# A change to a kernel

A Trainium2 kernel in raw Bass. Each change is traced through the code before it is run; then its result is given, and at the end why.

## The inputs

The reference program's inputs, by name, type and shape:

~~~text
L0_attn_inp: float32 [4, 2048, 512]
L0_attn_W_in: float32 [512, 2048]
L0_attn_conv_w: float32 [4, 1, 1024]
L0_attn_conv_b: float32 [1024]
L0_attn_W_x: float32 [1024, 32]
L0_attn_W_dt: float32 [1024, 1024]
L0_attn_b_dt: float32 [1024]
L0_attn_W_out: float32 [1024, 512]
L0_attn_A: float32 [1024, 16]
L0_attn_D: float32 [1024]
L0_ffn_W_r: float32 [512, 512]
L0_ffn_W_k: float32 [512, 512]
L0_ffn_W_v: float32 [512, 512]
L0_ffn_mu_r: float32 [512]
L0_ffn_mu_k: float32 [512]
~~~

## The kernel

This version passes the check below. Parts that the changes do not touch are left out, as marked.

~~~python
from contextlib import ExitStack
import concourse.bass as bass
from concourse import mybir
F32 = mybir.dt.float32
F32R = mybir.dt.float32r
ALU = mybir.AluOpType
ACT = mybir.ActivationFunctionType
P = 128
BATCH, SEQ, DM = 4, 2048, 512
DI, DS, KC = 1024, 16, 4
EPS = 1e-5
NB = DM // P
ND = DI // P
PAD_L, PAD_R = 1, 2
FT = 512
FJ = FT // P
FC = SEQ // FT
NX = FC
T = 256
TJ = T // P
TH = T + PAD_L + PAD_R
MC = SEQ // T
SG = 4
NG = DS // SG
NU = NG * ND
NH = 8
NM = 2
NL = 4
NA = 2
NP = 4
ROW = SEQ + PAD_L + PAD_R
TAIL = T + TH
def ffn_phase(nc, name, x_in, w_r, w_k, w_v, mu_r, mu_k, out, hT_pad=None):
    mixer = hT_pad is not None
    x_v = x_in.rearrange("b (c j p) d -> (b c) p j d", c=FC, p=P)
    out_v = out.rearrange("b (c j p) d -> (b c) p j d", c=FC, p=P)
    with ExitStack() as ctx:
        def sb(n, shape, dt=F32):
            return ctx.enter_context(nc.sbuf_tensor(f"{name}_{n}", shape, dt))
        def sem(n):
            return ctx.enter_context(nc.semaphore(f"{name}_{n}"))
# ... lines 42 to 44 left out
        mu = sb("mu", [P, 2, NB])
        half = sb("half", [P, FJ])
        x = sb("x", [P, NX, FJ, DM])
        stats = sb("stats", [P, FJ, 6])
        mv = sb("mv", [P, 2, FJ, 2])
        ve = sb("ve", [P, 2, FJ])
        rstd = sb("rstd", [P, 2, FJ])
        mark = sb("mark", [P, 1])
        hx = sb("hx", [P, FJ, DM])
        xhT = sb("xhT", [P, 2, NB, FT + 1])
        dsh = sb("dsh", [P, NB, FT])
        mix = sb("mix", [P, NB, FT])
        xr_hi = sb("xr_hi", [P, NB, FT], F32R)
        xr_lo = sb("xr_lo", [P, NB, FT], F32R)
        xk_hi = sb("xk_hi", [P, NB, FT], F32R)
        xk_lo = sb("xk_lo", [P, NB, FT], F32R)
        ka = sb("ka", [P, NB, FT])
        ka_hi = sb("ka_hi", [P, NB, FT], F32R)
        ka_lo = sb("ka_lo", [P, NB, FT], F32R)
        rt = sb("rt", [P, FJ, DM])
        h2 = sb("h2", [P, FJ, DM]) if mixer else None
        h2T = sb("h2T", [P, NB, TAIL]) if mixer else None
        zpad = h2T
        w_nat = (rt, ka, dsh)
        ps_kr = [ctx.enter_context(nc.psum_tensor(f"{name}_ps_kr{n}", [P, 512], F32)) for n in range(2)]
        ps_v = [ctx.enter_context(nc.psum_tensor(f"{name}_ps_v{n}", [P, 512], F32)) for n in range(FJ)]
        ps_t = [ctx.enter_context(nc.psum_tensor(f"{name}_ps_t{n}", [P, 512], F32)) for n in range(2)]
        s_id = sem("ident_made")
        s_w = sem("weights_loaded")
        s_x = [sem(f"x_loaded{n}") for n in range(NX)]
        s_wt = sem("weight_transposed")
        s_wh = sem("weight_high_ready")
        s_wc = sem("weight_split")
        s_st = sem("ln_chain")
        s_ve = sem("variance_ready")
        s_rs = sem("rstd_ready")
        s_hx = sem("hx_ready")
        s_t = sem("transposed")
        s_tc = sem("xhT_ready")
        s_prev = sem("prev_column_ready")
        s_dsh = sem("dsh_ready")
        s_mk = sem("xk_mixed")
# ... lines 87 to 100 left out
        s_t2 = sem("h2_transposed")
        s_t2c = sem("h2T_ready")
        s_pad = sem("pad_zeroed")
        s_out = sem("out_stored")
        s_ht = sem("hT_stored")
        block = ctx.enter_context(nc.Block())
        def over_chunks(eng, prologue, body):
            if prologue:
                prologue()
            with eng.Fori(0, BATCH - 1) as b:
                for c in range(FC):
                    body(b, c, FC * b + c, 0)
            for c in range(FC):
                body(BATCH - 1, c, FC * (BATCH - 1) + c, FC - c)
        def norms_before_2(i, left):
            return 2 * i + 3 - {1: 2, 2: 1}.get(left, 0)
        @block.sync
        def _(sp):
            for n, w in enumerate((w_r, w_k, w_v)):
                sp.dma_start(w_nat[n][:, :, :], w.rearrange("(o p) c -> p o c", p=P)).then_inc(s_w, 16)
            for n, m in enumerate((mu_r, mu_k)):
                sp.dma_start(mu[:, n, :], m.rearrange("(o p) -> p o", p=P),
                             allow_slow_non_contiguous=True).then_inc(s_w, 16)
            for c in range(NX):
                sp.dma_start(x[:, c], x_v[c]).then_inc(s_x[c], 16)
            if mixer:
                sp.wait_ge(s_pad, 1)
                for b in range(BATCH):
                    sp.dma_start(hT_pad[:, :, b * ROW:b * ROW + PAD_L], zpad[:, :, 0:PAD_L],
                                 allow_slow_non_contiguous=True).then_inc(s_ht, 16)
                    sp.dma_start(hT_pad[:, :, (b + 1) * ROW - PAD_R:(b + 1) * ROW], zpad[:, :, 0:PAD_R]).then_inc(s_ht, 16)
                sp.dma_start(hT_pad[:, :, BATCH * ROW:], zpad[:, :, :]).then_inc(s_ht, 16)
            pads = (2 * BATCH + 1) * 16 if mixer else 0
            def body(b, c, i, left):
                sp.wait_ge(s_xs if mixer else s_x1, i + 1)
                sp.dma_start(out_v[i], x[:, c]).then_inc(s_out, 16)
                if left == 0:
                    sp.wait_ge(s_out, 16 * (i + 1))
                    sp.dma_start(x[:, c], x_v[i + NX]).then_inc(s_x[c], 16)
                if mixer:
                    sp.wait_ge(s_t2c, NB * (i + 1))
                    sp.dma_start(hT_pad[:, :, bass.ds(ROW * b + PAD_L + c * FT, FT)], h2T[:, :, 0:FT]).then_inc(s_ht, 16)
            over_chunks(sp, None, body)
            sp.wait_ge(s_out, 16 * BATCH * FC)
            if mixer:
                sp.wait_ge(s_ht, pads + 16 * BATCH * FC)
        @block.gpsimd
        def _(pool):
            nc.gpsimd.memset(ident[:, :], 0.0).then_inc(s_id, 1)
            nc.gpsimd.memset(half[:, :], -0.5).then_inc(s_id, 1)
            pool.wait_ge(s_id, 2)
            nc.gpsimd.affine_select(out=ident[:, :], in_=ident[:, :], compare_op=ALU.not_equal, fill=1.0,
                                    base=0, pattern=[[-1, P]], channel_multiplier=1).then_inc(s_id, 1)
            if mixer:
                nc.gpsimd.memset(zpad[:, :, :], 0.0).then_inc(s_pad, 1)
            def power(which, k):
                pool.wait_ge(s_ve, k + 1)
                nc.gpsimd.tensor_tensor(rstd[:, which], ve[:, which], half[:, :], ALU.pow).then_inc(s_rs, 1)
            def shift(i, slot):
                pool.wait_ge(s_tc, NB * (i + 1))
                pool.wait_ge(s_prev, i + 1)
                if not (isinstance(i, int) and i == 0):
                    pool.wait_ge(s_xr, i)
                nc.gpsimd.tensor_tensor(dsh[:, :, :], xhT[:, slot, :, 1:FT + 1], xhT[:, slot, :, 0:FT],
                                        ALU.subtract).then_inc(s_dsh, 1)
            def prologue():
                power(0, 0)
                shift(0, 0)
                power(0, 1)
                shift(1, 1)
                power(0, 2)
            def body(b, c, i, left):
                if left == 0 or left > 2:
                    shift(i + 2, c % 2)
                if mixer:
                    power(1, norms_before_2(i, left))
                    pool.wait_ge(s_h2, FJ * (i + 1))
                    nc.gpsimd.tensor_tensor(x[:, c], x[:, c], h2[:, :, :], ALU.add).then_inc(s_xs, 1)
                if left == 0 or left > 3:
                    power(0, norms_before_2(i, left) + 1 if mixer else i + 3)
            over_chunks(pool, prologue, body)
        @block.scalar
        def _(act):
            def copy_weights():
                for g in range(3 * NB):
                    act.wait_ge(s_wt, g + 1)
                    nc.scalar.activation(w_hi[:, g // NB, g % NB, :], ps_t[g % 2][:, :], ACT.Copy).then_inc(s_wh, 1)
            def copy_xhT(i, slot, seq_start):
                if not (isinstance(i, int) and i < 2):
                    act.wait_ge(s_xr, i - 1)
                if seq_start:
                    nc.scalar.activation(xhT[:, slot, :, 0], ident[:, 0:NB], ACT.Copy, scale=0.0).then_inc(s_prev, 1)
                else:
                    act.wait_ge(s_tc, NB * i)
                    nc.scalar.activation(xhT[:, slot, :, 0], xhT[:, 1 - slot, :, FT], ACT.Copy).then_inc(s_prev, 1)
                for f in range(NB):
                    act.wait_ge(s_t, NB * i + f + 1)
                    nc.scalar.activation(xhT[:, slot, f, 1:FT + 1], ps_t[f % 2][:, :], ACT.Copy).then_inc(s_tc, 1)
            def high_xk(i):
                if not (isinstance(i, int) and i == 0):
                    act.wait_ge(s_kr, 2 * NB * i - NB)
                act.wait_ge(s_mk, NB * (i + 1))
                nc.scalar.activation(xk_hi[:, :, :], mix[:, :, :], ACT.Copy).then_inc(s_hi, 1)
            def high_xr(i):
                if not (isinstance(i, int) and i == 0):
                    act.wait_ge(s_kr, 2 * NB * i)
                act.wait_ge(s_mr, NB * (i + 1))
                nc.scalar.activation(xr_hi[:, :, :], mix[:, :, :], ACT.Copy).then_inc(s_hi, 1)
            def copy_k(i):
                for d in range(NB):
                    act.wait_ge(s_kr, 2 * NB * i + d + 1)
                    nc.scalar.activation(ka[:, d, :], ps_kr[d % 2][:, :], ACT.Relu).then_inc(s_kre, 1)
                    act.wait_ge(s_kre, 2 * NB * i + d + 1)
                    nc.scalar.activation(ka[:, d, :], ka[:, d, :], ACT.Square).then_inc(s_sq, 1)
                    act.wait_ge(s_sq, NB * i + d + 1)
                    nc.scalar.activation(ka_hi[:, d, :], ka[:, d, :], ACT.Copy).then_inc(s_relu, 1)
            def copy_r(i, tiles):
                if not (isinstance(i, int) and i == 0):
                    act.wait_ge(s_x1, i)
                for j in tiles:
                    act.wait_ge(s_kr, 2 * NB * i + NB + j + 1)
                    nc.scalar.activation(rt[:, j, :], ps_kr[j % 2][:, :], ACT.Tanh, scale=0.5).then_inc(s_kre, 1)
            def prologue():
                act.wait_ge(s_id, 3)
                copy_weights()
                copy_xhT(0, 0, True)
                high_xk(0)
                high_xr(0)
                copy_k(0)
                copy_xhT(1, 1, False)
                high_xk(1)
                copy_r(0, range(FJ))
                high_xr(1)
            def body(b, c, i, left):
                if left == 0 or left > 2:
                    copy_xhT(i + 2, c % 2, c + 2 == FC)
                if left == 0 or left > 1:
                    copy_k(i + 1)
                if left == 0 or left > 1:
                    copy_r(i + 1, range(2))
                if left == 0 or left > 2:
                    high_xk(i + 2)
                if left == 0 or left > 1:
                    copy_r(i + 1, range(2, FJ))
# ... lines 245 to 253 left out
        def _(dve):
            V = nc.vector
            def norm(which, src, dst, k, done, before):
# ... lines 257 to 267 left out
                for j in range(FJ):
                    V.tensor_scalar(dst[:, j, :], src[:, j, :], mv[:, which, j, 0:1], rstd[:, which, j:j + 1],
                                    ALU.subtract, ALU.mult).then_inc(done, 1)
            def norm1(i, slot, k, nth):
                dve.wait_ge(s_x[slot], 16 * nth)
                def free():
                    if not (isinstance(i, int) and i == 0):
                        dve.wait_ge(s_t, NB * i)
                norm(0, x[:, slot], hx, k, s_hx, free)
            def mixed(i, slot, n, lo, hi, done, low):
                dve.wait_ge(s_dsh, i + 1)
                if n == 0:
                    dve.wait_ge(s_xk, i + 1)
                elif not (isinstance(i, int) and i == 0):
                    dve.wait_ge(s_xr, i)
                for f in range(NB):
                    V.scalar_tensor_tensor(out=mix[:, f, :], in0=dsh[:, f, :], scalar=mu[:, n, f:f + 1],
                                           in1=xhT[:, slot, f, 0:FT], op0=ALU.mult, op1=ALU.add).then_inc(done, 1)
                dve.wait_ge(s_hi, 2 * i + 2 - n)
                V.tensor_tensor(lo[:, :, :], mix[:, :, :], hi[:, :, :].bitcast(F32), ALU.subtract).then_inc(low, 1)
            def mixed_k(i, slot):
                mixed(i, slot, 1, xk_lo, xk_hi, s_mk, s_xk)
            def mixed_r(i, slot):
                mixed(i, slot, 0, xr_lo, xr_hi, s_mr, s_xr)
            def split_k(i):
                for d in range(NB):
                    dve.wait_ge(s_relu, NB * i + d + 1)
                    V.tensor_tensor(ka_lo[:, d, :], ka[:, d, :], ka_hi[:, d, :].bitcast(F32),
                                    ALU.subtract).then_inc(s_ka, 1)
            dve.wait_ge(s_w, 5 * 16)
            for g in range(3 * NB):
                dve.wait_ge(s_wh, g + 1)
                V.tensor_tensor(w_lo[:, g // NB, g % NB, :], ps_t[g % 2][:, :],
                                w_hi[:, g // NB, g % NB, :].bitcast(F32), ALU.subtract).then_inc(s_wc, 1)
            norm1(0, 0, 0, 1)
            mixed_k(0, 0)
            mixed_r(0, 0)
            norm1(1, 1, 1, 1)
            split_k(0)
            mixed_k(1, 1)
            norm1(2, 2, 2, 1)
            mixed_r(1, 1)
            def body(b, c, i, left):
                for j in range(FJ):
                    dve.wait_ge(s_v, FJ * i + j + 1)
                    dve.wait_ge(s_kre, 2 * NB * i + NB + j + 1)
                    V.scalar_tensor_tensor(out=rt[:, j, :], in0=rt[:, j, :], scalar=1.0, in1=ps_v[j][:, :],
                                           op0=ALU.add, op1=ALU.mult).then_inc(s_vt, 1)
                dve.wait_ge(s_vt, FJ * (i + 1))
                for j in range(FJ):
                    ins = V.scalar_tensor_tensor(out=x[:, c, j, :], in0=rt[:, j, :], scalar=0.25,
                                                 in1=x[:, c, j, :], op0=ALU.mult, op1=ALU.add)
                ins.then_inc(s_x1, 1)
                if mixer:
                    dve.wait_ge(s_x1, i + 1)
                    def free():
                        if left in (1, 2):
                            dve.wait_ge(s_t2, NB * i)
                            dve.wait_ge(s_xs, i)
                    norm(1, x[:, c], h2, norms_before_2(i, left), s_h2, free)
                if left == 0 or left > 1:
                    split_k(i + 1)
                if left == 0 or left > 2:
                    mixed_k(i + 2, c % 2)
                if left == 0 or left > 3:
                    nth = (b if c + 3 < FC else b + 1) + 1
                    norm1(i + 3, (c + 3) % NX, norms_before_2(i, left) + 1 if mixer else i + 3, nth)
                if left == 0 or left > 2:
                    mixed_r(i + 2, c % 2)
            over_chunks(dve, None, body)
        @block.tensor
        def _(pe):
            M = nc.tensor
            def turn_weights():
                for g in range(3 * NB):
                    if g >= 2:
                        pe.wait_ge(s_wc, g - 1)
                    for o in range(NB):
                        ins = M.transpose(ps_t[g % 2][:, o * P:(o + 1) * P],
                                          w_nat[g // NB][:, o, (g % NB) * P:(g % NB + 1) * P], ident[:, :])
                    ins.then_inc(s_wt, 1)
            def turn(i, src, ready, done, copied_before):
                pe.wait_ge(ready, FJ * (i + 1))
                for f in range(NB):
                    copied_before(f)
                    for j in range(FJ):
                        ins = M.transpose(ps_t[f % 2][:, j * P:(j + 1) * P], src[:, j, f * P:(f + 1) * P], ident[:, :])
                    ins.then_inc(done, 1)
            def turn1(i):
                def bank(f):
                    if f >= 2:
                        pe.wait_ge(s_tc, NB * i + f - 1)
                    elif mixer and not (isinstance(i, int) and i < 3):
                        pe.wait_ge(s_t2c, NB * (i - 2))
                    elif isinstance(i, int) and i == 0:
                        pe.wait_ge(s_wc, 3 * NB)
                    else:
                        pe.wait_ge(s_tc, NB * i)
                turn(i, hx, s_hx, s_t, bank)
            def turn2(i):
                def bank(f):
                    if f >= 2:
                        pe.wait_ge(s_t2c, NB * i + f - 1)
                    elif isinstance(i, int) and i >= BATCH * FC - 2:
                        pe.wait_ge(s_tc, NB * BATCH * FC)
                        if i == BATCH * FC - 1:
                            pe.wait_ge(s_t2c, NB * i)
                    else:
                        pe.wait_ge(s_tc, NB * (i + 3))
                turn(i, h2, s_h2, s_t2, bank)
            def bank_free(n, first):
                if not (first and n < 2):
                    pe.wait_ge(s_kre, n - 1)
            def split_product(ps, terms):
                last = len(terms) - 1
                for n, (a_hi, a_lo, b_hi, b_lo) in enumerate(terms):
                    M.matmul(ps, a_hi, b_lo, start=(n == 0), stop=False)
                    M.matmul(ps, a_hi, b_hi, start=False, stop=False)
                    ins = M.matmul(ps, a_lo, b_hi, start=False, stop=(n == last))
                return ins
            def k_products(i):
                pe.wait_ge(s_xk, i + 1)
                for d in range(NB):
                    bank_free(2 * NB * i + d, isinstance(i, int) and i == 0 and d < 2)
                    o = slice(d * P, (d + 1) * P)
                    ins = split_product(ps_kr[d % 2][:, :], [
                        (w_hi[:, 1, f, o], w_lo[:, 1, f, o], xk_hi[:, f, :], xk_lo[:, f, :]) for f in range(NB)])
                    ins.then_inc(s_kr, 1)
            def r_products(i):
                pe.wait_ge(s_xr, i + 1)
                for j in range(FJ):
                    bank_free(2 * NB * i + NB + j, False)
                    t = slice(j * P, (j + 1) * P)
                    ins = split_product(ps_kr[j % 2][:, :], [
                        (xr_hi[:, f, t], xr_lo[:, f, t], w_hi[:, 0, f, :], w_lo[:, 0, f, :]) for f in range(NB)])
                    ins.then_inc(s_kr, 1)
            def v_products(i, c):
                pe.wait_ge(s_ka, NB * (i + 1))
                if c == 0:
                    pe.wait_ge(s_xk, i + 2)
                else:
                    pe.wait_ge(s_vt, FJ * i)
                for j in range(FJ):
                    t = slice(j * P, (j + 1) * P)
                    ins = split_product(ps_v[j][:, :], [
                        (ka_hi[:, d, t], ka_lo[:, d, t], w_hi[:, 2, d, :], w_lo[:, 2, d, :]) for d in range(NB)])
                    ins.then_inc(s_v, 1)
            def prologue():
                pe.wait_ge(s_id, 3)
                pe.wait_ge(s_w, 5 * 16)
                turn_weights()
                turn1(0)
                k_products(0)
                turn1(1)
                r_products(0)
            def body(b, c, i, left):
                v_products(i, c)
                if left == 0 or left > 2:
                    turn1(i + 2)
                if left == 0 or left > 1:
                    k_products(i + 1)
                    r_products(i + 1)
                if mixer:
                    turn2(i)
            over_chunks(pe, prologue, body)
def bcast(ap, n):
    return ap.unsqueeze(1).to_broadcast([ap.shape[0], n, ap.shape[1]])
def mixer_phase(nc, hT_pad, xs_in, w_in, conv_w, conv_b, w_x, w_dt, b_dt, w_out, a_mat, d_vec, bc_dram, out):
    xs_v = xs_in.rearrange("b (c j p) d -> (b c) p j d", c=MC, p=P)
    out_v = out.rearrange("b (c j p) d -> (b c) p j d", c=MC, p=P)
    LAST = BATCH * MC - 1
    with ExitStack() as ctx:
        def sb(n, shape):
            return ctx.enter_context(nc.sbuf_tensor(f"mx_{n}", shape, F32))
        def sem(n):
            return ctx.enter_context(nc.semaphore(f"mx_{n}"))
        ident = sb("ident", [P, P])
        w_in_sb = sb("w_in", [P, NB, 2 * DI])
        w_x_sb = sb("w_x", [P, ND, 2 * DS])
        w_dt_sb = sb("w_dt", [P, ND, DI])
        w_out_sb = sb("w_out", [P, ND, DM])
        cw = sb("cw", [P, KC, ND])
# ... lines 450 to 455 left out
        u = sb("u", [P, 2, ND, T])
        ct = sb("ct", [P, 2, T])
        en = sb("en", [P, 2, T])
        dl = sb("dl", [P, NL, T])
        du = sb("du", [P, 2, T])
        zs = sb("zs", [P, 2, T])
        gy = sb("gy", [P, 2, T])
        bs = sb("bs", [P, NG, SG, T])
        cs = sb("cs", [P, NG, SG, T])
        bc = sb("bc", [2 * DS, T])
        da = sb("da", [P, NA, SG, T])
        dbu = sb("dbu", [P, NM, SG, T])
        hp = sb("hp", [P, NH, SG, T])
        xo = sb("xo", [P, TJ, DM])
        ps_y = [ctx.enter_context(nc.psum_tensor(f"mx_ps_y{n}", [P, 512], F32)) for n in range(2)]
        ps_o = [ctx.enter_context(nc.psum_tensor(f"mx_ps_o{n}", [P, DM], F32)) for n in range(TJ)]
        ps_m = [ctx.enter_context(nc.psum_tensor(f"mx_ps_m{n}", [P, 512], F32)) for n in range(NP)]
        s_id = sem("ident_made")
        s_w = sem("w_in_loaded")
        s_wv = sem("vectors_loaded")
        s_wp = sem("weights_loaded")
        s_mean = sem("w_in_mean")
        s_cen = sem("w_in_centred")
        s_prep = sem("weights_scaled")
        s_ht = [sem(f"hT_loaded{n}") for n in range(2)]
        s_pi = sem("input_in_psum")
        s_pz = sem("gate_in_psum")
        s_pb = sem("bc_in_psum")
        s_pd = sem("dt_in_psum")
        s_po = sem("out_blocks_summed")
        s_c0 = sem("conv_tap0")
        s_cv = sem("conv_steps")
        s_cq = sem("conv_ready")
        s_ct = sem("conv_tanh")
        s_u = sem("u_ready")
        s_bc = sem("bc_copied")
        s_bcd = sem("bc_stored")
# ... lines 493 to 510 left out
        s_g = sem("gated")
        s_x = sem("xs_loaded")
        s_o = sem("out_ready")
        s_out = sem("out_stored")
# ... lines 515 to 517 left out
        AT = {
# ... lines 519 to 524 left out
        DT_EARLY = 4
        YG_AT = [NG * b + NG + 4 for b in range(ND)]
        OUT_AT = [n + 2 for n in YG_AT]
        EVAC_AT = [OUT_AT[-1] + 1]
        TAP, TANH, SILU = 2, 3, 3
        GATE, COPY = 2, 2
        RELU, EXP, ADD = 2, 2, 0
        LOG_AT = [AT["dt"][b] + 3 for b in range(1, ND, 2)]
        PAIR_LAG, SUM_LAG = 3, 4
        PAIRED = [n % NG != 0 for n in range(NU)]
        def due(units, n, i, lag=0):
            shifts = (1, 0) if is0(i) else (1, 0, -1)
            return [(b, s) for s in shifts for b, at in enumerate(units) if at + lag == n - NU * s]
        def is0(i):
            return isinstance(i, int) and i == 0
        order = []
        for n in range(NU):
# ... lines 542 to 546 left out
        def shift(kind, b):
            return 1 if AT["dt0" if kind == "dt" else kind][b] < 0 else 0
        def bank(kind, b, c, cp):
            s = shift(kind, b)
            if is0(c) and s:
                return ps_m[first_order.index((kind, b)) % NP]
            return ps_m[(len(first_order) + len(order) * ((cp - s) % 2) + order.index((kind, b, s))) % NP]
# ... lines 554 to 572 left out
        def _(sp):
            def load_hT(b, c, par):
                sp.dma_start(hT[:, par], hT_pad[:, :, bass.ds(ROW * b + T * c, TH)]).then_inc(s_ht[par], 16)
            def spread(g, dst, done, first):
                rows = bc_dram[first + SG * g:first + SG * (g + 1), :].rearrange("s t -> (s t)")
                sp.dma_start(dst[:, g].rearrange("p s t -> p (s t)"),
                             rows.unsqueeze(0).to_broadcast([P, SG * T])).then_inc(done[g], 16)
            def store_bc(i):
                sp.wait_ge(s_bc, 16 * (i + 1))
                sp.dma_start(bc_dram[:, :], bc[:, :]).then_inc(s_bcd, 16)
                sp.wait_ge(s_bcd, 16 * (i + 1))
            def chunk(i, par, b_next, c_next):
                if not is0(i):
                    sp.wait_ge(s_out, 16 * i)
                sp.dma_start(xo[:, :, :], xs_v[i]).then_inc(s_x, 16)
                store_bc(i + 1)
                for g in range(NG):
                    sp.wait_ge(s_m1, NU * i + NU - NG + g + 1)
                    spread(g, bs, s_bl, 0)
                    sp.wait_ge(s_m2, NU * i + NU - NG + g + 1)
                    spread(g, cs, s_cl, DS)
                    if g == 0:
                        sp.wait_ge(s_pz, ND * (i + 1))
                        load_hT(b_next, c_next, par)
                sp.wait_ge(s_o, i + 1)
                sp.dma_start(out_v[i], xo[:, :, :]).then_inc(s_out, 16)
            sp.dma_start(w_in_sb[:, :, :], w_in.rearrange("(f p) n -> p f n", p=P)).then_inc(s_w, 16)
            for dst, src in (
                (cw[:, :, :], conv_w.rearrange("k o (f p) -> p (k o) f", p=P)),
                (cb[:, :], conv_b.rearrange("(f p) -> p f", p=P)),
                (bdt[:, :], b_dt.rearrange("(f p) -> p f", p=P)),
                (d_sb[:, :], d_vec.rearrange("(f p) -> p f", p=P)),
                (a_sb[:, :, :], a_mat.rearrange("(f p) n -> p f n", p=P)),
            ):
                sp.dma_start(dst, src, allow_slow_non_contiguous=True).then_inc(s_wv, 16)
            load_hT(0, 0, 0)
            for dst, src in ((w_x_sb, w_x), (w_dt_sb, w_dt), (w_out_sb, w_out)):
                sp.dma_start(dst[:, :, :], src.rearrange("(f p) n -> p f n", p=P)).then_inc(s_wp, 16)
            load_hT(0, 1, 1)
            store_bc(0)
            for g in range(NG):
                spread(g, bs, s_bl, 0)
                spread(g, cs, s_cl, DS)
            def last_pair(b):
                for par in range(2):
                    chunk(MC * b + MC - 2 + par, par, b + 1, par)
            for par in range(2):
                chunk(par, par, 0, 2 + par)
            with sp.Fori(1, MC // 2 - 1) as c2:
                for par in range(2):
                    chunk(2 * c2 + par, par, 0, 2 * c2 + 2 + par)
            last_pair(0)
            with sp.Fori(1, BATCH) as b:
                with sp.Fori(0, MC // 2 - 1) as c2:
                    for par in range(2):
                        chunk(MC * b + 2 * c2 + par, par, b, 2 * c2 + 2 + par)
                last_pair(b)
            sp.wait_ge(s_out, 16 * (LAST + 1))
        @block.gpsimd
        def _(pool):
            G = nc.gpsimd
            G.memset(ident[:, :], 0.0).then_inc(s_id, 1)
            G.memset(mean_w, 1.0 / DM).then_inc(s_id, 1)
            pool.wait_ge(s_id, 2)
            G.affine_select(out=ident[:, :], in_=ident[:, :], compare_op=ALU.not_equal, fill=1.0,
                            base=0, pattern=[[-1, P]], channel_multiplier=1).then_inc(s_id, 1)
            def pairs(c, n):
                if PAIRED[n]:
                    k = n % NH
                    pool.wait_ge(s_m2, NU * c + n + 1)
                    G.tensor_tensor(hp[:, k, 0:2, :], hp[:, k, 0:2, :], hp[:, k, 2:4, :], ALU.add).then_inc(s_pr, 1)
            def body(i, par):
                for n in range(NU):
                    b, g = divmod(n, NG)
                    if g == 0:
                        pool.wait_ge(s_dl, ND * i + b + 1)
                        G.tensor_tensor(du[:, b % 2, :], dl[:, b % NL, :], u[:, par, b, :], ALU.mult).then_inc(s_du, 1)
                    if b == 0:
                        pool.wait_ge(s_bl[g], 16 * (i + 1))
                    if g == 0:
                        pool.wait_ge(s_du, ND * i + b + 1)
                    if not (is0(i) and n < NM):
                        pool.wait_ge(s_sc, 2 * NU * i + 2 * (n - NM + 1))
                    G.tensor_tensor(dbu[:, n % NM], bs[:, g], bcast(du[:, b % 2, :], SG), ALU.mult).then_inc(s_m1, 1)
                    if n >= PAIR_LAG:
                        pairs(i, n - PAIR_LAG)
                    elif not is0(i):
                        pairs(i - 1, NU + n - PAIR_LAG)
            over_chunks(pool, None, body, None, lambda: [pairs(LAST, n) for n in range(NU - PAIR_LAG, NU)])
        @block.scalar
        def _(act):
            A = nc.scalar
            def tap0(c, cp, b):
                act.wait_ge(s_pi, ND * c + b + 1)
                A.activation(u[:, cp, b, :], bank("in", b, c, cp)[:, 0:T], ACT.Identity, scale=cw[:, 0, b:b + 1],
                             bias=cb[:, b:b + 1]).then_inc(s_c0, 1)
            def conv_tanh(c, cp, b):
                act.wait_ge(s_cq, ND * c + b + 1)
                if b >= 2 or not is0(c):
                    act.wait_ge(s_u, ND * c + b - 1)
                A.activation(ct[:, b % 2, :], u[:, cp, b, :], ACT.Tanh).then_inc(s_ct, 1)
            def copy_bc(c, cp):
                act.wait_ge(s_pb, c + 1)
                if not is0(c):
                    act.wait_ge(s_bcd, 16 * c)
                A.activation(bc[:, :], bank("bc", 0, c, cp)[0:2 * DS, 0:T], ACT.Copy).then_inc(s_bc, 16)
            def relu(c, cp, b):
                ps = bank("dt", b, c, cp)[:, 0:T]
                act.wait_ge(s_pd, ND * c + b + 1)
                if b % 2 == 0 and not (is0(c) and b == 0):
                    act.wait_ge(s_dl, ND * c + b)
                A.activation(en[:, b % 2, :], ps, ACT.Abs, bias=bdt[:, b:b + 1]).then_inc(s_abs, 1)
                A.activation(dl[:, b % NL, :], ps, ACT.Relu, bias=bdt[:, b:b + 1]).then_inc(s_rl, 1)
            def exp_neg(c, b):
                act.wait_ge(s_abs, ND * c + b + 1)
                A.activation(en[:, b % 2, :], en[:, b % 2, :], ACT.Exp, scale=-1.0).then_inc(s_en, 1)
            def log(c, pair):
                act.wait_ge(s_en, ND * c + 2 * pair + 2)
                A.activation(en[:, :, :], en[:, :, :], ACT.Ln, bias=1.0).then_inc(s_sp, 1)
            def gate_tanh(c, cp, b):
                act.wait_ge(s_pz, ND * c + b + 1)
                if b >= 2 or not is0(c):
                    act.wait_ge(s_g, ND * c + b - 1)
                A.activation(zs[:, b % 2, :], bank("gate", b, c, cp)[:, 0:T], ACT.Tanh, scale=0.5).then_inc(s_zt, 1)
            def keep(c, n):
                b, g = divmod(n, NG)
                A.activation(hst[:, b, SG * g:SG * (g + 1)], hp[:, n % NH, :, T - 1], ACT.Copy).then_inc(s_st, 1)
            def prologue():
                act.wait_ge(s_wv, 16 * 5)
                act.wait_ge(s_prep, 2)
                for b in range(ND):
                    tap0(0, 0, b)
                    conv_tanh(0, 0, b)
                copy_bc(0, 0)
                A.preload_act_table_set("natural_log_exp_and_others")
                for b in range(ND):
                    if AT["dt"][b] + RELU < 0:
                        relu(0, 0, b)
                    if AT["dt"][b] + EXP < 0:
                        exp_neg(0, b)
                    if b % 2 and LOG_AT[b // 2] < 0:
                        log(0, b // 2)
                A.preload_act_table_set("exp_and_others")
            def body(i, par):
                for n in range(NU):
                    b, g = divmod(n, NG)
                    if g == 0:
                        act.wait_ge(s_dl, ND * i + b + 1)
                    for half in range(2):
                        if half == 0 and not (is0(i) and n < NA):
                            act.wait_ge(s_sc, 2 * NU * i + 2 * (n - NA + 1))
                            keep(i if n >= NA else i - 1, (n - NA) % NU)
                        for k in range(2):
                            s = SG * g + 2 * half + k
                            ins = A.activation(da[:, n % NA, s % SG, :], dl[:, b % NL, :], ACT.Exp, scale=a_sb[:, b, s:s + 1])
                        ins.then_inc(s_da, 1)
                        if half == 0:
                            for bb, s in due(AT["in"], n, i, TAP):
                                tap0(i + s, (par + s) % 2, bb)
# ... lines 732 to 746 left out
            def epilogue():
                for n in range(NU - NA, NU):
                    act.wait_ge(s_sc, 2 * (NU * LAST + n + 1))
                    keep(LAST, n)
            over_chunks(act, prologue, body, None, epilogue)
        @block.vector
        def _(dve):
            V = nc.vector
            def weights():
                dve.wait_ge(s_wv, 16 * 5)
                V.tensor_scalar(cw[:, :, :], cw[:, :, :], 0.5, None, ALU.mult).then_inc(s_prep, 1)
                V.tensor_scalar(cb[:, :], cb[:, :], 0.5, None, ALU.mult).then_inc(s_prep, 1)
                for c in range(2 * DI // 512):
                    dve.wait_ge(s_mean, c + 1)
                    for f in range(NB):
                        w = w_in_sb[:, f, 512 * c:512 * (c + 1)]
                        ins = V.tensor_tensor(w, w, ps_m[c % 2][:, :], ALU.subtract)
                    ins.then_inc(s_cen, 1)
                dve.wait_ge(s_prep, 2)
            def conv(c, cp, b, step):
                q = u[:, cp, b, :]
                if step == 1:
                    dve.wait_ge(s_c0, ND * c + b + 1)
                else:
                    dve.wait_ge(s_cv, (KC - 2) * (ND * c + b) + step - 1)
                V.scalar_tensor_tensor(out=q, in0=bank("in", b, c, cp)[:, step:step + T], scalar=cw[:, step, b:b + 1],
                                       in1=q, op0=ALU.mult, op1=ALU.add).then_inc(s_cq if step == KC - 1 else s_cv, 1)
            def silu(c, cp, b):
                dve.wait_ge(s_ct, ND * c + b + 1)
                q = u[:, cp, b, :]
                V.scalar_tensor_tensor(out=q, in0=ct[:, b % 2, :], scalar=1.0, in1=q,
                                       op0=ALU.add, op1=ALU.mult).then_inc(s_u, 1)
            def add_log(c, pair):
                d = dl[:, 2 * pair % NL:2 * pair % NL + 2, :]
                dve.wait_ge(s_sp, ND // 2 * c + pair + 1)
                V.tensor_tensor(d, d, en[:, :, :], ALU.add).then_inc(s_dl, 2)
            def gate(c, cp, b):
                dve.wait_ge(s_zt, ND * c + b + 1)
                z = zs[:, b % 2, :]
                V.scalar_tensor_tensor(out=z, in0=z, scalar=1.0, in1=bank("gate", b, c, cp)[:, 0:T],
                                       op0=ALU.add, op1=ALU.mult).then_inc(s_zs, 1)
            def gated(c, cp, b):
                y = gy[:, b % 2, :]
                dve.wait_ge(s_r, NU * c + NG * (b + 1))
                if b >= 2 or not is0(c):
                    dve.wait_ge(s_po, ND * c + b - 1)
                V.scalar_tensor_tensor(out=y, in0=u[:, cp, b, :], scalar=d_sb[:, b:b + 1],
                                       in1=ps_y[b % 2][:, 0:T], op0=ALU.mult, op1=ALU.add).then_inc(s_yd, 1)
                dve.wait_ge(s_zs, ND * c + b + 1)
                dve.wait_ge(s_yd, ND * c + b + 1)
                V.tensor_tensor(y, y, zs[:, b % 2, :], ALU.mult).then_inc(s_g, 1)
            def residual(c):
                dve.wait_ge(s_po, ND * (c + 1))
                dve.wait_ge(s_x, 16 * (c + 1))
                for j in range(TJ):
                    ins = V.tensor_tensor(xo[:, j, :], ps_o[j][:, :], xo[:, j, :], ALU.add)
                ins.then_inc(s_o, 1)
            def times_c(c, n):
                b, g = divmod(n, NG)
                if b == 0:
                    dve.wait_ge(s_cl[g], 16 * (c + 1))
                h = hp[:, n % NH]
                dve.wait_ge(s_st, NU * c + n + 1)
                V.tensor_tensor(h, h, cs[:, g], ALU.mult).then_inc(s_m2, 1)
            def scans(i, n, half):
                b, g = divmod(n, NG)
                dve.wait_ge(s_da, 2 * (NU * i + n) + half + 1)
                for k in range(2):
                    s = 2 * half + k
                    ins = V.tensor_tensor_scan(hp[:, n % NH, s, :], da[:, n % NA, s, :], dbu[:, n % NM, s, :],
                                               hst[:, b, SG * g + s:SG * g + s + 1], ALU.mult, ALU.add)
                ins.then_inc(s_sc, 1)
            def prologue():
                weights()
                for b in range(ND):
                    for step in range(1, KC):
                        conv(0, 0, b, step)
                    silu(0, 0, b)
                for pair, at in enumerate(LOG_AT):
                    if at + ADD < 0:
                        add_log(0, pair)
                dve.wait_ge(s_wp, 16 * 3)
                V.tensor_scalar(w_out_sb[:, :, :], w_out_sb[:, :, :], 0.5, None, ALU.mult).then_inc(s_prep, 1)
            seq = {}
            def sequence(b):
                if not is0(b):
                    dve.wait_ge(s_st, NU * MC * b)
                V.memset(hst[:, :, :], 0.0).then_inc(s_rst, 1)
                seq["now"] = b
            def finish(i, par, n):
                for b, s in due(AT["in"], n, i, SILU):
                    silu(i + s, (par + s) % 2, b)
                for b, s in due(AT["gate"], n, i, GATE):
                    gate(i + s, (par + s) % 2, b)
                for pair, s in due(LOG_AT, n, i, ADD):
                    add_log(i + s, pair)
                for b, s in due(YG_AT, n, i):
                    gated(i + s, (par + s) % 2, b)
                for _, s in due(EVAC_AT, n, i):
                    residual(i + s)
            def body(i, par):
                for n in range(NU):
# ... lines 849 to 852 left out
                    if n == 0:
                        if not is0(i):
                            dve.wait_ge(s_st, NU * i)
                        dve.wait_ge(s_rst, seq["now"] + 1)
                    dve.wait_ge(s_m1, NU * i + n + 1)
                    if not (is0(i) and n < NH):
                        dve.wait_ge(s_r, NU * i + n - NH + 1)
                    scans(i, n, 0)
# ... lines 861 to 865 left out
                    if n > 0:
                        times_c(i, n - 1)
                    elif not is0(i):
                        times_c(i - 1, NU - 1)
                    for step in steps[3]:
                        step()
                    finish(i, par, n)
            def epilogue():
                times_c(LAST, NU - 1)
                for b, at in enumerate(YG_AT):
                    if at >= NU:
                        gated(LAST, LAST % 2, b)
                residual(LAST)
            over_chunks(dve, prologue, body, sequence, epilogue)
        @block.tensor
        def _(pe):
            M = nc.tensor
            def evacuated(kind, b, c):
                if kind == "in":
                    pe.wait_ge(s_cq, ND * c + b + 1)
                elif kind == "bc":
                    pe.wait_ge(s_bc, 16 * (c + 1))
                elif kind == "dt":
                    pe.wait_ge(s_rl, ND * c + b + 1)
                else:
                    pe.wait_ge(s_zs, ND * c + b + 1)
            def bank_free(kind, b, c):
                s = shift(kind, b)
                if is0(c) and s:
                    at = first_order.index((kind, b)) - NP
                    if at >= 0:
                        evacuated(*first_order[at], 0)
                    else:
                        pe.wait_ge(s_cen, 2 * DI // 512)
                    return
                i, at = c - s, order.index((kind, b, s)) - NP
                if at < 0 and is0(i):
                    evacuated(*first_order[at], 0)
                    return
                if order[at][0] == "skip":
                    at -= NP
                evacuated(order[at][0], order[at][1], i + order[at][2] - (1 if at < 0 else 0))
            def input_product(c, cp, b):
                bank_free("in", b, c)
                if b == 0:
                    pe.wait_ge(s_ht[cp], 8 * (c - cp) + 16)
                ps = bank("in", b, c, cp)
                for f in range(NB):
                    ins = M.matmul(ps[:, 0:TH], w_in_sb[:, f, b * P:(b + 1) * P], hT[:, cp, f, :],
                                   start=(f == 0), stop=(f == NB - 1))
                ins.then_inc(s_pi, 1)
            def gate_product(c, cp, b):
                bank_free("gate", b, c)
                ps = bank("gate", b, c, cp)
                for f in range(NB):
                    ins = M.matmul(ps[:, 0:T], w_in_sb[:, f, DI + b * P:DI + (b + 1) * P], hT[:, cp, f, PAD_L:PAD_L + T],
                                   start=(f == 0), stop=(f == NB - 1))
                ins.then_inc(s_pz, 1)
            def bc_product(c, cp):
                bank_free("bc", 0, c)
                pe.wait_ge(s_u, ND * (c + 1))
                for k in range(ND):
                    ins = M.matmul(bank("bc", 0, c, cp)[0:2 * DS, 0:T], w_x_sb[:, k, :], u[:, cp, k, :],
                                   start=(k == 0), stop=(k == ND - 1))
                ins.then_inc(s_pb, 1)
            def dt_products(c, cp, b, ks):
                if ks[0] == 0:
                    bank_free("dt", b, c)
                    pe.wait_ge(s_u, ND * (c + 1))
                for k in ks:
                    ins = M.matmul(bank("dt", b, c, cp)[:, 0:T], w_dt_sb[:, k, b * P:(b + 1) * P],
                                   u[:, cp, k, :], start=(k == 0), stop=(k == ND - 1), skip_group_check=True)
                if ks[-1] == ND - 1:
                    ins.then_inc(s_pd, 1)
            def out_product(c, b):
                pe.wait_ge(s_g, ND * c + b + 1)
                if b == 0 and not is0(c):
                    pe.wait_ge(s_o, c)
                for j in range(TJ):
                    ins = M.matmul(ps_o[j][:, :], gy[:, b % 2, j * P:(j + 1) * P], w_out_sb[:, b, :],
                                   start=(b == 0), stop=(b == ND - 1), skip_group_check=True)
                ins.then_inc(s_po, 1)
            def sum_states(c, n):
                b, g = divmod(n, NG)
                if g == 0 and (b >= 2 or not is0(c)):
                    pe.wait_ge(s_yd, ND * c + b - 1)
                if PAIRED[n]:
                    pe.wait_ge(s_pr, sum(PAIRED) * c + sum(PAIRED[:n + 1]))
                else:
                    pe.wait_ge(s_m2, NU * c + n + 1)
                states = SG // 2 if PAIRED[n] else SG
                for k in range(states):
                    ins = M.matmul(ps_y[b % 2][:, 0:T], ident[:, :], hp[:, n % NH, k, :],
                                   start=(g == 0 and k == 0), stop=(g == NG - 1 and k == states - 1),
                                   skip_group_check=True)
                ins.then_inc(s_r, 1)
            def prologue():
                pe.wait_ge(s_id, 3)
                pe.wait_ge(s_w, 16)
                for c in range(2 * DI // 512):
                    if c >= 2:
                        pe.wait_ge(s_cen, c - 1)
                    for f in range(NB):
                        ins = M.matmul(ps_m[c % 2][:, :], mean_w, w_in_sb[:, f, 512 * c:512 * (c + 1)],
                                       start=(f == 0), stop=(f == NB - 1))
                    ins.then_inc(s_mean, 1)
                for kind, b in first_order:
                    if kind == "in":
                        input_product(0, 0, b)
                    elif kind == "bc":
                        pe.wait_ge(s_wp, 16 * 3)
                        bc_product(0, 0)
                    else:
                        dt_products(0, 0, b, range(ND))
                pe.wait_ge(s_prep, 3)
            def body(i, par):
                for n in range(NU):
                    for b, s in due(OUT_AT, n, i):
                        out_product(i + s, b)
                    for b, s in due(AT["dt"], n, i):
                        if not (is0(i + s) and shift("dt", b)):
                            dt_products(i + s, (par + s) % 2, b, range(DT_EARLY, ND))
                    for b, s in due(AT["bc"], n, i):
# ... lines 989 to 995 left out
                    if n >= SUM_LAG:
                        sum_states(i, n - SUM_LAG)
                    elif not is0(i):
                        sum_states(i - 1, NU + n - SUM_LAG)
            def epilogue():
                for n in range(NU, NU + NG + SUM_LAG + 2):
                    for b, at in enumerate(OUT_AT):
                        if at == n:
                            out_product(LAST, b)
                    if n - SUM_LAG < NU:
                        sum_states(LAST, n - SUM_LAG)
            over_chunks(pe, prologue, body, None, epilogue)
def program(nc, inp, w_in, conv_w, conv_b, w_x, w_dt, b_dt, w_out, a_mat, d_vec, w_r, w_k, w_v, mu_r, mu_k, out):
    xs = nc.dram_tensor("xs_scratch", (BATCH, SEQ, DM), F32).ap()
    x2 = nc.dram_tensor("x2_scratch", (BATCH, SEQ, DM), F32).ap()
    hT_pad = nc.dram_tensor("hT_scratch", (P, NB, BATCH * ROW + TAIL), F32).ap()
    bc_dram = nc.dram_tensor("bc_scratch", (2 * DS, T), F32).ap()
    ffn_phase(nc, "f1", inp, w_r, w_k, w_v, mu_r, mu_k, xs, hT_pad)
    mixer_phase(nc, hT_pad, xs, w_in, conv_w, conv_b, w_x, w_dt, b_dt, w_out, a_mat, d_vec, bc_dram, x2)
    ffn_phase(nc, "f2", x2, w_r, w_k, w_v, mu_r, mu_k, out)
_INS = ["L0_attn_inp", "L0_attn_W_in", "L0_attn_conv_w", "L0_attn_conv_b", "L0_attn_W_x", "L0_attn_W_dt",
        "L0_attn_b_dt", "L0_attn_W_out", "L0_attn_A", "L0_attn_D", "L0_ffn_W_r", "L0_ffn_W_k", "L0_ffn_W_v",
        "L0_ffn_mu_r", "L0_ffn_mu_k"]
def kernel(**inputs):
# ... lines 1020 to 1024 left out
    for name in _INS:
        a = np.ascontiguousarray(inputs[name])
        arrays[f"in_{name}"] = a
        args.append(nc.dram_tensor(f"in_{name}", a.shape, mybir.dt.from_np(a.dtype), kind="ExternalInput").ap())
    args.append(nc.dram_tensor("out_dram", (BATCH, SEQ, DM), F32, kind="ExternalOutput").ap())
# ... lines 1030 to 1033 left out
~~~

## The check

Each version is built for the chip and then run in the instruction-level simulator with its race detector on. The run must end, and the outputs must be finite and agree with the reference within bounds. A version can fail by a data race, a semaphore race, a deadlock, NaN or inf, wrong values, a read of memory that it has not written, or a refusal by the build. The simulator fills memory that was never written with NaN and refuses most reads of bytes that still belong to an earlier tile. The race detector takes semaphore waits and drains, with what follows from them, as order. Queue order serves between TensorE's matmuls and transposes, except in the row-tile case below; on another engine it does not order a compute instruction's write after an earlier compute instruction's read, whatever the distance. It also counts as data races, when nothing orders them, two engines on one PSUM bank and 32-partition quadrant, reads included; two matmuls from different row tiles of one tiling mode into one bank and quadrant; and two Pool instructions in which different Q7 cores both read or both write the same 16 partitions, the cores being counted from each operand's start partition. A wait on an engine's compute instruction covers its earlier compute instructions. Most reads of SBUF or PSUM bytes last written under another tensor's name are refused, padding included.

## Change 1, to the kernel above

~~~diff
--- before.py
+++ after.py
@@ -65,7 +65,7 @@
         h2 = sb("h2", [P, FJ, DM]) if mixer else None
         h2T = sb("h2T", [P, NB, TAIL]) if mixer else None
         zpad = h2T
-        w_nat = (rt, ka, dsh)
+        w_nat = (rt[:, :, :], ka[:, :, :], x[:, NX - 1])
         ps_kr = [ctx.enter_context(nc.psum_tensor(f"{name}_ps_kr{n}", [P, 512], F32)) for n in range(2)]
         ps_v = [ctx.enter_context(nc.psum_tensor(f"{name}_ps_v{n}", [P, 512], F32)) for n in range(FJ)]
         ps_t = [ctx.enter_context(nc.psum_tensor(f"{name}_ps_t{n}", [P, 512], F32)) for n in range(2)]
@@ -116,12 +116,15 @@
             return 2 * i + 3 - {1: 2, 2: 1}.get(left, 0)
         @block.sync
         def _(sp):
+            sp.dma_start(x[:, 0], x_v[0]).then_inc(s_x[0], 16)
             for n, w in enumerate((w_r, w_k, w_v)):
-                sp.dma_start(w_nat[n][:, :, :], w.rearrange("(o p) c -> p o c", p=P)).then_inc(s_w, 16)
+                sp.dma_start(w_nat[n], w.rearrange("(o p) c -> p o c", p=P)).then_inc(s_w, 16)
             for n, m in enumerate((mu_r, mu_k)):
                 sp.dma_start(mu[:, n, :], m.rearrange("(o p) -> p o", p=P),
                              allow_slow_non_contiguous=True).then_inc(s_w, 16)
-            for c in range(NX):
+            for c in range(1, NX):
+                if c == NX - 1:
+                    sp.wait_ge(s_wt, 3 * NB)
                 sp.dma_start(x[:, c], x_v[c]).then_inc(s_x[c], 16)
             if mixer:
                 sp.wait_ge(s_pad, 1)
@@ -222,8 +225,8 @@
                     nc.scalar.activation(rt[:, j, :], ps_kr[j % 2][:, :], ACT.Tanh, scale=0.5).then_inc(s_kre, 1)
             def prologue():
                 act.wait_ge(s_id, 3)
+                copy_xhT(0, 0, True)
                 copy_weights()
-                copy_xhT(0, 0, True)
                 high_xk(0)
                 high_xr(0)
                 copy_k(0)
@@ -294,12 +297,12 @@
                     dve.wait_ge(s_relu, NB * i + d + 1)
                     V.tensor_tensor(ka_lo[:, d, :], ka[:, d, :], ka_hi[:, d, :].bitcast(F32),
                                     ALU.subtract).then_inc(s_ka, 1)
+            norm1(0, 0, 0, 1)
             dve.wait_ge(s_w, 5 * 16)
             for g in range(3 * NB):
                 dve.wait_ge(s_wh, g + 1)
                 V.tensor_tensor(w_lo[:, g // NB, g % NB, :], ps_t[g % 2][:, :],
                                 w_hi[:, g // NB, g % NB, :].bitcast(F32), ALU.subtract).then_inc(s_wc, 1)
-            norm1(0, 0, 0, 1)
             mixed_k(0, 0)
             mixed_r(0, 0)
             norm1(1, 1, 1, 1)
@@ -342,6 +345,8 @@
                 for g in range(3 * NB):
                     if g >= 2:
                         pe.wait_ge(s_wc, g - 1)
+                    else:
+                        pe.wait_ge(s_tc, NB)
                     for o in range(NB):
                         ins = M.transpose(ps_t[g % 2][:, o * P:(o + 1) * P],
                                           w_nat[g // NB][:, o, (g % NB) * P:(g % NB + 1) * P], ident[:, :])
@@ -359,9 +364,7 @@
                         pe.wait_ge(s_tc, NB * i + f - 1)
                     elif mixer and not (isinstance(i, int) and i < 3):
                         pe.wait_ge(s_t2c, NB * (i - 2))
-                    elif isinstance(i, int) and i == 0:
-                        pe.wait_ge(s_wc, 3 * NB)
-                    else:
+                    elif not (isinstance(i, int) and i == 0):
                         pe.wait_ge(s_tc, NB * i)
                 turn(i, hx, s_hx, s_t, bank)
             def turn2(i):
@@ -414,9 +417,9 @@
                     ins.then_inc(s_v, 1)
             def prologue():
                 pe.wait_ge(s_id, 3)
+                turn1(0)
                 pe.wait_ge(s_w, 5 * 16)
                 turn_weights()
-                turn1(0)
                 k_products(0)
                 turn1(1)
                 r_products(0)
@@ -596,7 +599,9 @@
                         load_hT(b_next, c_next, par)
                 sp.wait_ge(s_o, i + 1)
                 sp.dma_start(out_v[i], xo[:, :, :]).then_inc(s_out, 16)
-            sp.dma_start(w_in_sb[:, :, :], w_in.rearrange("(f p) n -> p f n", p=P)).then_inc(s_w, 16)
+            for half in range(2):
+                columns = slice(half * DI, (half + 1) * DI)
+                sp.dma_start(w_in_sb[:, :, columns], w_in[:, columns].rearrange("(f p) n -> p f n", p=P)).then_inc(s_w, 16)
             for dst, src in (
                 (cw[:, :, :], conv_w.rearrange("k o (f p) -> p (k o) f", p=P)),
                 (cb[:, :], conv_b.rearrange("(f p) -> p f", p=P)),
@@ -961,8 +966,8 @@
                 ins.then_inc(s_r, 1)
             def prologue():
                 pe.wait_ge(s_id, 3)
-                pe.wait_ge(s_w, 16)
                 for c in range(2 * DI // 512):
+                    pe.wait_ge(s_w, 16 * (512 * c // DI + 1))
                     if c >= 2:
                         pe.wait_ge(s_cen, c - 1)
                     for f in range(NB):
~~~

### Trace

1. The hunks in order.
 - `w_nat` becomes three APs: `rt`, `ka`, `x[:, NX - 1]`. The third replaces `dsh`.
 - SP in `ffn_phase`: `x[:, 0]` loads first on `s_x[0]`. The weights use `w_nat[n]` on `s_w`. Slots 1 to 3 follow, slot 3 behind `s_wt >= 12`.
 - ACT: `copy_xhT(0, 0, True)` goes ahead of `copy_weights()`.
 - DVE: `norm1(0, 0, 0, 1)` goes ahead of the `s_w` wait and the weight split.
 - PE `turn_weights`: g < 2 waits `s_tc >= 4`.
 - PE `turn1`: the `s_wc >= 12` wait for i = 0 is gone.
 - PE prologue: `turn1(0)` comes before the `s_w` wait and `turn_weights()`.
 - Mixer SP: the `w_in_sb` load is split into two column halves, 16 each on the one `s_w`.
 - Mixer PE: `s_w >= 16 * (512 * c // DI + 1)` per trip replaces a single `s_w >= 16`.

2. Shape of the new staging. `x` is `[P, NX, FJ, DM]` = [128, 4, 4, 512], so `x[:, 3]` is [128, 4, 512]. `w.rearrange("(o p) c -> p o c")` of a 512 x 512 weight has the same shape. The other two are full slices of [128, 4, 512]. `turn_weights` indexes `w_nat[g // NB][:, o, ...]`, still three dimensions. It fits.

3. Is slot 3 overwritten while w_v is still read? SP waits `s_wt >= 3 * NB` = 12 before `sp.dma_start(x[:, c], x_v[c])` with c = 3. The twelfth `s_wt` is the last transpose of w_v. PE had waited `s_w >= 80` before them, the total of all five DMAs, so the staging write is ordered before the reload as well. The only reader of `s_x[3]` is the later norm of slot 3, which waits for 16, and the staging DMA does not touch that semaphore.

4. Does the new order deadlock?
 - DVE `norm1(0)` needs `s_x[0] >= 16`, issued first on SP with no wait. Its statistics feed Pool's `power(0, 0)`, the first item after `ident` and `half`, which returns `s_rs`. The norm body is partly left out (its lines before the final loop), so its internal waits are not checked here.
 - It then gives `s_hx` = 4. PE `turn1(0)` waits for 4 and issues f = 0 and f = 1 without a bank wait. For f = 2 it waits `s_tc >= 1`, for f = 3 `s_tc >= 2`.
 - ACT, now in `copy_xhT` first, takes `s_t >= 1` to 4 and raises `s_tc` to 4. PE passes `s_tc >= 4` at g = 0 and g = 1.
 - ACT then copies the weights, DVE subtracts, and PE at g = 2 waits `s_wc >= 1`, at g = 11 `s_wc >= 10`. SP waits on `s_wt` only after all weights and `mu` are issued. No cycle appears.

5. Banks `ps_t[0]` and `ps_t[1]`. The first `turn1(0)` has no earlier user in its phase. At g = 0 and 1, `s_tc >= 4` covers all ACT reads of the xhT transposes. The last weights use g = 10 (bank 0) and g = 11 (bank 1). The next user is `turn1(1)`, whose f = 0 waits only `s_tc >= NB * 1` = 4, already met. Is the evacuation of g = 10 and 11 ordered before it? `k_products(0)` stands between on PE and waits `s_xk >= 1`. That increment comes from `mixed_k(0, 0)` on DVE, after all twelve subtractions, and a wait on an engine's compute instruction covers its earlier compute instructions. Each subtraction waited `s_wh >= g + 1`, so the ACT reads are covered too.

6. Removed `s_wc >= 12` and the weight reads. `k_products(0)` reads `w_hi` and `w_lo`; the same `s_xk >= 1` covers both. The r and v products come later on PE.

7. `dsh`, `ka` and `rt`. Pool's `shift(0, 0)` may now write `dsh` while weights are being turned; `dsh` no longer holds a weight, so nothing is lost. `copy_k(0)` writes `ka` after `s_kr >= 1`, which lies behind all weight transposes on PE. `copy_r(0, ...)` writes `rt` after `s_kr >= 5`. `mu` is first read in `mixed_k`, after DVE's `s_w >= 80`.

8. `copy_xhT(0, 0, True)` writes column 0 from `ident[:, 0:NB]` after `s_id >= 3`, which still stands before it. `s_prev` becomes 1 as earlier. This closes.

9. Mixer load, operands. Half 0 writes columns 0:1024, half 1 columns 1024:2048; both sides are [128, 4, 1024] with a contiguous last dimension. All of `w_in_sb` is written across the two DMAs.

10. Mixer load, counts. 512 * c // 1024 is 0, 0, 1, 1 for c = 0 to 3, so PE waits 16, 16, 32, 32. Which increments can meet the 16? SP issues half 0 and half 1 back to back:
 `sp.dma_start(w_in_sb[:, :, columns], ...).then_inc(s_w, 16)`
 with no wait between them. The Trainium skill's page "DMA: Bandwidth & Descriptors" says that each participating engine posts its own +1, that completion is not FIFO per issuing engine, and that with two DMAs in flight on one semaphore the lower wait can pass before the first DMA has fully landed. Twelve increments of half 0 and four of half 1 also make 16.

11. Does anything else hold the second DMA back or stop PE reading? Before the first matmul PE waits only `s_id >= 3` and `s_w >= 16`; then `M.matmul(ps_m[c % 2][:, :], mean_w, w_in_sb[:, f, 0:512])` reads half 0. Nothing on SP before the second half load depends on half 0's completion. DVE's first in-place `w_in_sb` subtraction waits `s_mean >= 1`, which itself rests on that ambiguous wait. So the fault is real: two unordered increments on `s_w`, and a wait at 16 that either can meet.

12. Do the other shared semaphores show the same pattern? `s_wv` (80) and `s_wp` (48) are waited on only at their totals. FFN `s_w` is waited on only at 80. `s_ht` in the mixer is per parity, each next load coming after PE has consumed the previous one. `s_out` in the FFN's loop is waited on before the next store; the last chunks wait only for the total. The intermediate wait of 16 is unlike these.

13. Weighing. The FFN reordering closes, its riskiest point being `turn1(1)` reusing `ps_t` behind `s_xk`. The mixer's `s_w >= 16` has two in-flight DMAs behind it, independent of schedule. The stale read of `w_in_sb` is the consequence of the same fault, but the ambiguous wait itself is what should be met first. The forecast is a semaphore race in the mixer prologue.

Verdict before the run: it fails with a semaphore race (chance of passing: 4 in 100).

### Result

The version failed with a semaphore race.

~~~text
SemaphoreRace: PE (I-12457) waits for semaphore $138 mx_w_in_loaded >= 16, which can be met by SP (I-3692) (incremented it to 16) and also by SP (I-3693) (incremented it to 32): on hardware the wait may pass after either.
~~~

## Trying a fix

Steps 10 and 11 found it. I-3692 and I-3693 are SP's two half loads, raising $138 to 16 and 32; I-12457 is PE's wait at 16. Each half needs its own semaphore, which keeps both loads in flight; no other printed load wait has this slip.

~~~diff
--- before.py
+++ after.py
@@ -475,5 +475,5 @@
         ps_m = [ctx.enter_context(nc.psum_tensor(f"mx_ps_m{n}", [P, 512], F32)) for n in range(NP)]
         s_id = sem("ident_made")
-        s_w = sem("w_in_loaded")
+        s_w = [sem(f"w_in_loaded{n}") for n in range(2)]
         s_wv = sem("vectors_loaded")
         s_wp = sem("weights_loaded")
@@ -602,5 +602,5 @@
             for half in range(2):
                 columns = slice(half * DI, (half + 1) * DI)
-                sp.dma_start(w_in_sb[:, :, columns], w_in[:, columns].rearrange("(f p) n -> p f n", p=P)).then_inc(s_w, 16)
+                sp.dma_start(w_in_sb[:, :, columns], w_in[:, columns].rearrange("(f p) n -> p f n", p=P)).then_inc(s_w[half], 16)
             for dst, src in (
                 (cw[:, :, :], conv_w.rearrange("k o (f p) -> p (k o) f", p=P)),
@@ -968,5 +968,5 @@
                 pe.wait_ge(s_id, 3)
                 for c in range(2 * DI // 512):
-                    pe.wait_ge(s_w, 16 * (512 * c // DI + 1))
+                    pe.wait_ge(s_w[512 * c // DI], 16)
                     if c >= 2:
                         pe.wait_ge(s_cen, c - 1)
~~~

Each semaphore now receives 16 from one DMA, so its wait can be met only by that half. Trips 0 and 1 wait on the first half, trips 2 and 3 on the second, before any product or subtraction touches those columns. The patch costs one semaphore. A left-out use of the old name is unlikely. A fault hidden behind the first is the main risk, though the reordered FFN prologue closes by steps 3 to 8. Chance of passing: 90 in 100.

The patched version passed the check.

The run confirms that the message's race is gone and that the rest of the change passes with it in the simulator; the patched version was not run on a chip. The patch cures the fault and gives up one more semaphore, no overlap. "Each half needs its own semaphore" is too strong: an SP wait between the loads would also order the counts, at the price of their overlap. No other printed place needs mending.

## Why change 1 failed

The deciding rule comes from the Trainium skill's page "DMA: Bandwidth & Descriptors": a DMA's 16 is made of parts posted as its engines finish, so a count below the total of two unordered DMAs on one semaphore belongs to neither. Before the change, one load and one wait for its full count protected these lines.

The result on a chip could be wrong: the matmul with `mean_w` could read columns of half 0 not yet landed (not run).

The trace in hindsight. The forecast was right, by the right cause. Steps 10 and 11 decided it, and both hold.

One detail of step 4 is false: in the phase `f1`, `power(0, 0)` is not the first Pool item after `ident` and `half`, because `nc.gpsimd.memset(zpad[:, :, :], 0.0)` stands between them. That memset waits for nothing, so the finding of no cycle stands.

Step 4 left the statistics part of `norm` unchecked, as it is left out. The patched version keeps the FFN reordering and passes, which settles for the simulator the doubts of steps 3 to 8 on bank reuse, staging in `x[:, NX - 1]` and deadlock. Step 12's finding that the other shared semaphores it lists are sound agrees with that run.

To carry over. When several DMAs raise one semaphore, as after a split that lets a consumer start early, check every wait below the total: unless the issue of the later DMA is ordered after the completion of the earlier, each part that is waited on separately needs its own semaphore.
